# A change to a kernel

A Trainium2 kernel in Tile for eight cores. Each change is traced through the code before it is run; then its result is given, and at the end why.

## The inputs

From the reference program:

~~~python
kernel_name = 'mk_macaron_d1_jaxref_r8_e16eb8'
_drawn_inputs = setup_float32
def setup_float32(seed: int=0):
    np.random.seed(seed)
    _w = jnp.asarray
    def _L0_attn_setup():
        import jax, jax.numpy as jnp
        import numpy as np
        B, S, E, H, G = (2, 256, 256, 16, 4)
        D = E // H
        key = jax.random.key(0)
        ks = jax.random.split(key, 7)
        scale = 1.0 / np.sqrt(E)
        x = jax.random.normal(ks[0], (B, S, E), dtype=jnp.float32)
        Wq = jax.random.normal(ks[1], (H, E, D), dtype=jnp.float32) * scale
        bq = jax.random.normal(ks[2], (H, D), dtype=jnp.float32) * 0.02
        Wk = jax.random.normal(ks[3], (G, E, D), dtype=jnp.float32) * scale
        bk = jax.random.normal(ks[4], (G, D), dtype=jnp.float32) * 0.02
        Wv = jax.random.normal(ks[5], (G, E, D), dtype=jnp.float32) * scale
        bv = jax.random.normal(ks[6], (G, D), dtype=jnp.float32) * 0.02
        return {'x': x, 'Wq': Wq, 'bq': bq, 'Wk': Wk, 'bk': bk, 'Wv': Wv, 'bv': bv}
    _L0_attn_in = _L0_attn_setup()
    def _L0_ffn_setup():
        import jax, jax.numpy as jnp
        import numpy as np
        D_MODEL = 256
        D_EXPERT = 1024
        EPS = 1e-08
        def ternary_quant(w):
            scale = jnp.mean(jnp.abs(w)) + EPS
            q = jnp.clip(jnp.round(w / scale), -1.0, 1.0) * scale
            return w + jax.lax.stop_gradient(q - w)
        key = jax.random.key(0)
        k_x, k_up, k_gate, k_down = jax.random.split(key, 4)
        std_in = 1.0 / np.sqrt(D_MODEL)
        std_exp = 1.0 / np.sqrt(D_EXPERT)
        return {'x': jax.random.normal(k_x, (4, 256, D_MODEL), dtype=jnp.float32), 'W_up': jax.random.normal(k_up, (D_EXPERT, D_MODEL), dtype=jnp.float32) * std_in, 'W_gate': jax.random.normal(k_gate, (D_EXPERT, D_MODEL), dtype=jnp.float32) * std_in, 'W_down': jax.random.normal(k_down, (D_MODEL, D_EXPERT), dtype=jnp.float32) * std_exp}
    _L0_ffn_in = _L0_ffn_setup()
    _d = {'L0_attn_x': _L0_attn_in['x'], 'L0_attn_Wq': _L0_attn_in['Wq'], 'L0_attn_bq': _L0_attn_in['bq'], 'L0_attn_Wk': _L0_attn_in['Wk'], 'L0_attn_bk': _L0_attn_in['bk'], 'L0_attn_Wv': _L0_attn_in['Wv'], 'L0_attn_bv': _L0_attn_in['bv'], 'L0_ffn_W_up': _L0_ffn_in['W_up'], 'L0_ffn_W_gate': _L0_ffn_in['W_gate'], 'L0_ffn_W_down': _L0_ffn_in['W_down']}
    _x0 = _d['L0_attn_x']
    _d['L0_attn_x'] = jax.random.normal(jax.random.fold_in(jax.random.key(0), 1), (16, 256, 256), dtype=_x0.dtype)
    del _x0
    return _d
def setup_float32(seed=0):
    import zlib
    import numpy as np
    out = dict(_drawn_inputs(seed))
    spreads = {}
    factors = {'L0_attn_bq': 8.0, 'L0_attn_bk': 8.0}
    for name, (base, spread) in spreads.items():
        noise = np.random.default_rng([zlib.crc32(name.encode()), seed]).standard_normal(out[name].shape)
        drawn = base * np.exp(spread * noise) if base else spread * noise
        out[name] = jnp.asarray(drawn.astype(out[name].dtype))
    for name, factor in factors.items():
        out[name] = (out[name] * factor).astype(out[name].dtype)
    return out
def setup_inputs():
    return {k: jnp.asarray(v).astype(jnp.bfloat16) for k, v in setup_float32(0).items()}
~~~

## The kernel

This version passes the check below.

~~~python
from contextlib import ExitStack
from concourse import bass, mybir
from concourse.libnrt import (
    PhysicalAddress,
    get_dma_mask_from_physical,
    logical_to_physical_core_id,
)
F32 = mybir.dt.float32
I32 = mybir.dt.int32
BF = mybir.dt.bfloat16
ALU = mybir.AluOpType
ACT = mybir.ActivationFunctionType
AX = mybir.AxisListType
PSUM = bass.MemoryType.PSUM
ET = mybir.EngineType
POOL = ET.Pool
CORES = ("core_a", "core_b", "hbm")
NW = 1024 * 256
NC = 8
WARM = 30
ORDER = """
0g 1g 2g 0c 1c 0d 2c 1d 3c 2d 0n 3c 1n 0q 1q 0s 3d 1s 2n 2q 0p 1s 3n 2s 3q 0n 3s 3s 1p C 0t 2p 0c 1n 3p 1c 0d 1c 2n 1d 2c 3n 2c 3c 2d V 3c 3d
"""
def input_shard_spec():
    return {"L0_attn_x": (CORES, None, None)}
def kernel(tc, ins, outs):
    nc = tc.nc
    x_d = ins["L0_attn_x"]
    out = outs[0]
    with (
        tc.tile_pool(name="const", bufs=1) as cp,
        tc.tile_pool(name="wk", bufs=2) as wk,
        tc.tile_pool(name="ps", bufs=8, space=PSUM) as psp,
        ExitStack() as late,
    ):
        def bank(name="bank"):
            return psp.tile([128, 512], F32, tag="s", name=name)
        x_sb = cp.tile([128, 4, 256], BF, name="x_sb")
        wraw = {nm: cp.tile([128, 2, 1024] if nm != "down" else [128, 8, 256], BF, name=f"w_{nm}")
                for nm in ("up", "gate", "down")}
        def w_half(nm, h):
            return wraw[nm][:, :, 512 * h:512 * h + 512] if nm != "down" else wraw[nm][:, 4 * h:4 * h + 4, :]
        def load_w(nm):
            src = ins[f"L0_ffn_W_{nm}"]
            for h in range(2):
                nc.sync.dma_start_transpose(out=w_half(nm, h), in_=src[512 * h:512 * h + 512, :] if nm != "down"
                                            else src[:, 512 * h:512 * h + 512])
        nc.sync.dma_start(out=x_sb[:], in_=x_d.rearrange("b (h p) d -> p (b h) d", p=128))
        load_w("up")
        load_w("gate")
        load_w("down")
        early = ExitStack()
        early.enter_context(tc.manual_schedule(engines={ET.PE, ET.Activation, ET.DVE, ET.Pool, ET.SP}))
        ident = cp.tile([128, 128], BF, name="ident")
        nc.gpsimd.memset(ident[:], 1.0)
        nc.gpsimd.affine_select(out=ident[:], in_=ident[:], compare_op=ALU.is_equal, fill=0.0,
                                base=0, pattern=[[-1, 128]], channel_multiplier=1)
        hmean = cp.tile([128, 128], F32, name="hmean")
        nc.gpsimd.memset(hmean[:], 0.5 / NW)
        mhalf = cp.tile([128, 4], F32, name="mhalf")
        nc.gpsimd.memset(mhalf[:], -0.5)
        warm = bank()
        for _ in range(WARM):
            nc.tensor.matmul(warm[:, 0:128], lhsT=ident[:], rhs=ident[:], start=True, stop=True)
        dummy = cp.tile([128, 1], F32, name="dummy")
        nc.scalar.activation(out=dummy[:], in_=mhalf[:, 0:1], func=ACT.Silu)
        wq = cp.tile([128, 2, 4, 4, 32], BF, name="wq")
        wkk = cp.tile([128, 2, 4, 32], BF, name="wkk")
        wv = cp.tile([128, 2, 4, 16], BF, name="wv")
        bq = cp.tile([128, 4], BF, name="bq")
        bk = cp.tile([128, 1], BF, name="bk")
        bv = cp.tile([128, 64], BF, name="bv")
        for t in (wq, wkk, bq, bk):
            nc.gpsimd.memset(t[:], 0.0)
        Wq = ins["L0_attn_Wq"].rearrange("(g i) (t p) d -> t p i g d", g=4, p=128)
        Wk = ins["L0_attn_Wk"].rearrange("g (t p) d -> t p g d", p=128)
        Wv = ins["L0_attn_Wv"].rearrange("g (t p) d -> t p g d", p=128)
        for t in range(2):
            for i in range(4):
                nc.sync.dma_start(out=wq[:, t, i, :, 0:16], in_=Wq[t, :, i])
            nc.sync.dma_start(out=wkk[:, t, :, 0:16], in_=Wk[t])
            nc.sync.dma_start(out=wv[:, t], in_=Wv[t])
        bqd = ins["L0_attn_bq"].rearrange("(g i) d -> g d i", g=4)
        for g in range(4):
            nc.sync.dma_start(out=bq[32 * g:32 * g + 16, :], in_=bqd[g])
            nc.sync.dma_start(out=bk[32 * g:32 * g + 16, :], in_=ins["L0_attn_bk"][g, :].unsqueeze(1))
        nc.sync.dma_start(out=bv[:], in_=ins["L0_attn_bv"].rearrange("(o g) d -> o (g d)", o=1).broadcast_to([128, 64]))
        scl = {}
        qT = {}
        half = {}
        def sums(nm, on_dve, hs=(0, 1)):
            if 0 in hs:
                half[nm] = cp.tile([128, 2], F32, name=f"as_{nm}")
            asum = half[nm]
            for h in hs:
                wf = w_half(nm, h)
                if h in on_dve:
                    nc.vector.tensor_reduce(out=asum[:, h:h + 1], in_=wf, op=ALU.add, axis=AX.XY,
                                            apply_absolute_value=True)
                else:
                    junk = wk.tile([128, 1024], BF, tag="junk", bufs=1)
                    nc.scalar.activation(out=junk[:].rearrange("p (a b) -> p a b", a=wf.shape[1]), in_=wf,
                                         func=ACT.Abs, accum_out=asum[:, h:h + 1])
        def threshold(nm):
            asum = half[nm]
            tot = bank()
            for h in range(2):
                nc.tensor.matmul(tot[:, 0:1], lhsT=hmean[:], rhs=asum[:, h:h + 1], start=(h == 0), stop=(h == 1))
            hm = cp.tile([128, 1], F32, name=f"hm_{nm}")
            if nm == "down":
                nc.scalar.copy(out=hm[:], in_=tot[:, 0:1])
            else:
                nc.vector.tensor_copy(out=hm[:], in_=tot[:, 0:1])
            half[nm] = hm
            s = cp.tile([128, 1], F32, name=f"s_{nm}")
            nc.gpsimd.tensor_scalar(out=s[:], in0=hm[:], scalar1=2.0, scalar2=1e-8, op0=ALU.mult, op1=ALU.add)
            scl[nm] = s
            qT[nm] = [cp.tile([128, 2, 512] if nm != "down" else [128, 4, 256], BF, name=f"q_{nm}{h}")
                      for h in range(2)]
        def quant_down():
            hm = half["down"]
            edge = {sgn: cp.tile([128, 1], F32, name=f"edge{sgn}") for sgn in (1, -1)}
            for sgn, e in edge.items():
                nc.gpsimd.tensor_scalar(out=e[:], in0=hm[:], scalar1=0.5e-8, scalar2=sgn * (1 + 2.0 ** -23),
                                        op0=ALU.add, op1=ALU.mult)
            s2 = []
            for sgn, e in edge.items():
                sn = wk.tile([128, 4, 256], BF, tag="sn", bufs=2)
                nc.scalar.activation(out=sn[:], in_=w_half("down", 0), func=ACT.Sign, bias=e[:])
                s2.append(sn)
            nc.gpsimd.tensor_tensor(out=qT["down"][0][:], in0=s2[0][:], in1=s2[1][:], op=ALU.add)
            def rest():
                c2 = []
                for sgn, op in ((1, ALU.is_gt), (-1, ALU.is_lt)):
                    c = wk.tile([128, 4, 256], BF, tag="q" + "ab"[sgn < 0], bufs=3)
                    nc.vector.tensor_scalar(out=c[:], in0=w_half("down", 1), scalar1=edge[sgn][:], scalar2=2.0,
                                            op0=op, op1=ALU.mult)
                    c2.append(c)
                nc.vector.tensor_tensor(out=qT["down"][1][:], in0=c2[0][:], in1=c2[1][:], op=ALU.subtract)
            return rest
        def quant(nm, h, eng):
            hm = half[nm]
            w = w_half(nm, h)
            q = qT[nm][h]
            a = wk.tile(list(q.shape), BF, tag="qa", bufs=3)
            b = wk.tile(list(q.shape), BF, tag="qb", bufs=3)
            nc.vector.tensor_scalar(out=a[:], in0=w, scalar1=hm[:], scalar2=0.5e-8,
                                    op0=ALU.subtract, op1=ALU.is_gt)
            nc.vector.tensor_scalar(out=b[:], in0=w, scalar1=hm[:], scalar2=-0.5e-8,
                                    op0=ALU.add, op1=ALU.is_lt)
            eng.tensor_tensor(out=q[:], in0=a[:], in1=b[:], op=ALU.subtract)
        def stats(src):
            mv = wk.tile([128, 2], F32, tag="mv", bufs=4)
            st = wk.tile([128, 6], F32, tag="st", bufs=4)
            nc.vector.bn_stats(out=st[:], in_=src)
            nc.vector.bn_aggr(out=mv[:], in_=st[:])
            rstd(mv[:, 1:2])
            return mv
        def rstd(v):
            nc.gpsimd.tensor_scalar(out=v, in0=v, scalar1=1e-5, scalar2=None, op0=ALU.add)
            nc.gpsimd.tensor_tensor(out=v, in0=v, in1=mhalf[:, 0:v.shape[1]], op=ALU.pow)
        def normed(src, mv, t):
            xT = wk.tile([128, 2, 128], BF, tag="xT", bufs=6)
            ps = bank(f"T{t}")
            pv = ps[:].bitcast(BF)
            xn = wk.tile([128, 256], BF, tag="xn", bufs=4)
            nc.vector.tensor_scalar(out=xn[:], in0=src, scalar1=mv[:, 0:1],
                                    scalar2=mv[:, 1:2], op0=ALU.subtract, op1=ALU.mult)
            for k in range(2):
                nc.tensor.transpose(pv[:, k * 128:k * 128 + 128], xn[:, k * 128:(k + 1) * 128], ident[:])
            nc.vector.tensor_copy(out=xT[:], in_=pv[:, 0:256].rearrange("p (k t) -> p k t", k=2))
            return xT
        cy = cp.tile([128, 1], F32, name="cy")
        hsu = cp.tile([128, 1], F32, name="hsu")
        mode = ["silu"]
        def ffn(xT, res, dst, t):
            hid = wk.tile([128, 8, 128], BF, tag="hid", bufs=4)
            for eh in range(2):
                pu, pg = bank(f"u{t}"), bank(f"g{t}")
                for p, nm in ((pu, "up"), (pg, "gate")):
                    for e in range(4):
                        for k in range(2):
                            nc.tensor.matmul(p[:, e * 128:(e + 1) * 128],
                                             lhsT=qT[nm][eh][:, k, e * 128:(e + 1) * 128],
                                             rhs=xT[:, k, :], start=(k == 0), stop=(k == 1))
                    if nm == "up":
                        sg = wk.tile([128, 512], BF, tag="sg", bufs=4)
                        if mode[0] == "silu":
                            nc.scalar.activation(out=sg[:], in_=pu[:], func=ACT.Silu, scale=scl["up"][:])
                        else:
                            th = wk.tile([128, 512], BF, tag="th", bufs=4)
                            nc.scalar.activation(out=th[:], in_=pu[:], func=ACT.Tanh, scale=hsu[:])
                            nc.vector.scalar_tensor_tensor(out=sg[:], in0=th[:], scalar=1.0, in1=pu[:],
                                                           op0=ALU.add, op1=ALU.mult)
                        yield
                hv = hid[:, 4 * eh:4 * eh + 4, :].rearrange("p a b -> p (a b)")
                if mode[0] == "silu":
                    nc.vector.tensor_tensor(out=hv, in0=pg[:], in1=sg[:], op=ALU.mult)
                else:
                    nc.vector.scalar_tensor_tensor(out=hv, in0=pg[:], scalar=hsu[:], in1=sg[:],
                                                   op0=ALU.mult, op1=ALU.mult)
                yield
            py = bank(f"d{t}")
            for et in range(8):
                nc.tensor.matmul(py[:, 0:256], lhsT=hid[:, et, :], rhs=qT["down"][et // 4][:, et % 4, :],
                                 start=(et == 0), stop=(et == 7))
            nc.vector.scalar_tensor_tensor(out=dst, in0=py[:, 0:256], scalar=cy[:], in1=res,
                                           op0=ALU.mult, op1=ALU.add)
        QT = [cp.tile([128, 4, 128], BF, name=f"QT{t}") for t in range(4)]
        KT = [cp.tile([128, 128], BF, name=f"KT{t}") for t in range(4)]
        va = [cp.tile([128, 4, 17], BF, name=f"va{t}") for t in range(4)]
        for t in range(4):
            nc.gpsimd.memset(va[t][:, :, 16:17], 1.0)
        def qkv(xT, t):
            pk = bank(f"k{t}")
            for k in range(2):
                nc.tensor.matmul(pk[:, 0:128], lhsT=wkk[:, k].rearrange("p g d -> p (g d)"),
                                 rhs=xT[:, k, :], start=(k == 0), stop=(k == 1))
            for k in range(2):
                nc.tensor.matmul(pk[:, 128:192], lhsT=xT[:, k, :],
                                 rhs=wv[:, k].rearrange("p g d -> p (g d)"),
                                 start=(k == 0), stop=(k == 1))
            nc.vector.tensor_scalar(out=KT[t][:], in0=pk[:, 0:128], scalar1=bk[:], scalar2=None, op0=ALU.add)
            pq = bank(f"q{t}")
            for i in range(4):
                for k in range(2):
                    nc.tensor.matmul(pq[:, i * 128:(i + 1) * 128],
                                     lhsT=wq[:, k, i].rearrange("p g d -> p (g d)"),
                                     rhs=xT[:, k, :], start=(k == 0), stop=(k == 1))
            nc.vector.tensor_tensor(out=QT[t][:], in0=pq[:].rearrange("p (i q) -> p i q", i=4),
                                    in1=bq[:].unsqueeze(2).broadcast_to([128, 4, 128]), op=ALU.add)
            nc.vector.tensor_tensor(out=va[t][:, :, 0:16], in0=pk[:, 128:192].rearrange("p (g d) -> p g d", g=4),
                                    in1=bv[:].rearrange("p (g d) -> p g d", g=4), op=ALU.add)
        def scores(kt, qt):
            P = wk.tile([128, 4, 4, 128], BF, tag="P", bufs=6)
            for g in range(4):
                sl = slice(32 * g, 32 * g + 16)
                p = bank(f"s{kt}{qt}")
                nc.tensor.matmul(p[:], lhsT=KT[kt][sl, :], rhs=QT[qt][sl, :, :], start=True, stop=True)
                nc.scalar.activation(out=P[:, g], in_=p[:].rearrange("p (i q) -> p i q", i=4),
                                     func=ACT.Exp, scale=0.25)
                if kt == qt and g % 2 == 1:
                    o = P[:, g - 1:g + 1]
                    nc.gpsimd.affine_select(out=o, in_=o, compare_op=ALU.is_ge, fill=0.0, base=0,
                                            pattern=[[0, 2], [0, 4], [1, 128]], channel_multiplier=-1)
            return P
        rls = cp.tile([128, 4, 16], F32, name="rls")
        def pv(Ps, t, res, dst):
            po = bank(f"p{t}")
            pov = po[:, 0:272].rearrange("p (h c) -> p h c", h=16)
            for g in range(4):
                for i in range(4):
                    for n, (kt, P) in enumerate(Ps):
                        nc.tensor.matmul(pov[:, 4 * g + i, :], lhsT=P[:, g, i, :], rhs=va[kt][:, g, :],
                                         start=(n == 0), stop=(n == len(Ps) - 1))
            weigh(pov, t, res, dst)
        def weigh(pov, t, res, dst):
            nc.vector.reciprocal(out=rls[:, t, :], in_=pov[:, :, 16])
            on = wk.tile([128, 256], F32, tag="on")
            nc.vector.tensor_tensor(out=on[:].rearrange("p (h c) -> p h c", h=16), in0=pov[:, :, 0:16],
                                    in1=rls[:, t, :].unsqueeze(2).broadcast_to([128, 16, 16]), op=ALU.mult)
            add = nc.gpsimd if t >= 2 else nc.vector
            add.tensor_tensor(out=dst, in0=on[:], in1=res, op=ALU.add)
        x1 = [cp.tile([128, 256], F32, name=f"x1{t}") for t in range(4)]
        x2 = [cp.tile([128, 256], F32, name=f"x2{t}") for t in range(4)]
        yo = [cp.tile([128, 256], BF, name=f"yo{t}") for t in range(4)]
        land = [cp.tile([128, NC - 1, 256], BF, name=f"land{t}") for t in range(4)]
        ov = out.rearrange("(r b) (h p) d -> p r (b h) d", r=NC, p=128)
        for t in land:
            nc.sync.dma_start(out=t[:], in_=ins["L0_ffn_W_up"][0:896, :].rearrange("(r p) d -> p r d", p=128))
        raws = [wk.tile([128, 6], F32, tag="st", bufs=4, name="st") for t in range(4)]
        mv0 = [cp.tile([128, 2, 2], F32, name=f"mv0{b}") for b in range(2)]
        for t in range(4):
            nc.vector.bn_stats(out=raws[t][:], in_=x_sb[:, t, :])
            if t % 2 == 1:
                for h in range(2):
                    nc.vector.bn_aggr(out=mv0[t // 2][:, h, :], in_=raws[t - 1 + h][:])
                rstd(mv0[t // 2][:, :, 1])
        xT = [None] * 4
        xps = {}
        def norm_x(t):
            if t % 2 == 0:
                xps[t // 2] = bank()[:].bitcast(BF)
            xn = wk.tile([128, 256], BF, tag="xn", bufs=4)
            mv = mv0[t // 2]
            nc.vector.tensor_scalar(out=xn[:], in0=x_sb[:, t, :], scalar1=mv[:, t % 2, 0:1],
                                    scalar2=mv[:, t % 2, 1:2], op0=ALU.subtract, op1=ALU.mult)
            for k in range(2):
                nc.tensor.transpose(xps[t // 2][:, t % 2 * 256 + k * 128:t % 2 * 256 + k * 128 + 128],
                                    xn[:, k * 128:(k + 1) * 128], ident[:])
        def evac_x(b, copy):
            xt = cp.tile([128, 2, 2, 128], BF, name=f"xt{b}")
            copy(out=xt[:], in_=xps[b][:, 0:512].rearrange("p (h k t) -> p h k t", h=2, k=2))
            for h in range(2):
                xT[2 * b + h] = xt[:, h]
        def fill(n, rhs):
            for _ in range(n):
                nc.tensor.matmul(warm[:, 0:rhs.shape[-1]], lhsT=ident[:], rhs=rhs, start=True, stop=True)
        sums("up", ())
        sums("gate", ())
        sums("down", ())
        norm_x(0)
        norm_x(1)
        evac_x(0, nc.vector.tensor_copy)
        threshold("up")
        norm_x(2)
        norm_x(3)
        fill(3, wraw["up"][:, 0, 0:512])
        quant("up", 0, nc.vector)
        quant("up", 1, nc.vector)
        evac_x(1, nc.vector.tensor_copy)
        threshold("gate")
        quant("gate", 0, nc.vector)
        first = [ffn(xT[t], x_sb[:, t, :], x1[t][:], t) for t in range(4)]
        next(first[0])
        threshold("down")
        rest = quant_down()
        next(first[1])
        next(first[2])
        nc.gpsimd.tensor_scalar(out=hsu[:], in0=scl["up"][:], scalar1=0.5, scalar2=None, op0=ALU.mult)
        nc.gpsimd.tensor_tensor(out=cy[:], in0=scl["gate"][:], in1=scl["down"][:], op=ALU.mult)
        nc.gpsimd.tensor_scalar(out=cy[:], in0=cy[:], scalar1=0.25, scalar2=None, op0=ALU.mult)
        early.close()
        quant("gate", 1, nc.vector)
        rest()
        def ship(t):
            cc = link[0]
            for arm in tc.SwitchCoreId([POOL]):
                rank = arm.logical % NC
                root = logical_to_physical_core_id(arm.logical % 128 - rank, arm.node_id_4 & 1, trn_type="TRN2")
                if rank == 0:
                    total = 0
                    for r in range(1, NC):
                        ph = logical_to_physical_core_id(arm.logical % 128 + r, arm.node_id_4 & 1, trn_type="TRN2")
                        total += bin(get_dma_mask_from_physical(ph, root)).count("1")
                    cc.wait_entry_barrier(synchronizes=[land[t][:]])
                    cc.wait_inc(cc.sems[t], total, acquire=[land[t][:]])
                else:
                    pa = PhysicalAddress.from_phys(root, node_id=arm.node_id_4)
                    cc.remote_dma(land[t][:, rank - 1, :], yo[t][:], remote_sem=cc.sems[t],
                                  pid=pa.pnc, routing_id=pa.rid,
                                  dma_engine_mask=get_dma_mask_from_physical(arm.pa.phys, root))
            nc.sync.dma_start(out=ov[:, 0, t], in_=yo[t][:])
            nc.sync.dma_start(out=ov[:, 1:NC, t], in_=land[t][:])
        Pt = {}
        def chain(t):
            yield from first[t]
            mv = stats(x1[t][:])
            yield
            xt = normed(x1[t][:], mv, t)
            yield
            qkv(xt, t)
            yield
            kts = range(t, t - t % 2 - 1, -1)
            for kt in kts:
                Pt[kt, t] = scores(kt, t)
                yield
            pv([(kt, Pt[kt, t]) for kt in kts], t, x1[t][:], x2[t][:])
            mv = stats(x2[t][:])
            yield
            xt = normed(x2[t][:], mv, t)
            yield
            yield from ffn(xt, x2[t][:], yo[t][:], t)
            ship(t)
            yield
        votes = cp.tile([16, NC, 4], F32, name="votes")
        flag = cp.tile([16, 1], I32, name="flag")
        def vote():
            lo = wk.tile([128, 64], F32, tag="lo", bufs=1)
            ok = wk.tile([128, 64], F32, tag="ok", bufs=1)
            cnt = wk.tile([128, 1], F32, tag="cnt", bufs=1)
            r = rls[:].rearrange("p t h -> p (t h)")
            nc.vector.tensor_scalar(out=lo[:], in0=r, scalar1=1e-30, scalar2=None, op0=ALU.is_ge)
            nc.vector.tensor_scalar(out=ok[:], in0=r, scalar1=1e20, scalar2=None, op0=ALU.is_le)
            nc.vector.tensor_tensor(out=ok[:], in0=ok[:], in1=lo[:], op=ALU.mult)
            nc.vector.tensor_reduce(out=cnt[:], in_=ok[:], op=ALU.add, axis=AX.X)
            tot = bank()
            nc.tensor.matmul(tot[:, 0:1], lhsT=hmean[:], rhs=cnt[:], start=True, stop=True)
            mine = cp.tile([16, 4], F32, name="mine")
            nc.vector.tensor_scalar(out=mine[:], in0=tot[0:16, 0:1].broadcast_to([16, 4]),
                                    scalar1=(128 * 64 - 0.5) * 0.5 / NW, scalar2=None, op0=ALU.is_lt)
            cc = link[0]
            cc.remote_dma_broadcast_einops(votes[:], mine[:], remote_sem=cc.sems[4], repeat="R p f -> S p R f")
            cc.wait_inc(cc.sems[4], 16, acquire=[votes[:]])
            bad = wk.tile([16, 1], F32, tag="bad", bufs=1)
            nc.vector.tensor_reduce(out=bad[:], in_=votes[:, :, 0], op=ALU.add, axis=AX.X)
            nc.vector.tensor_copy(out=flag[:], in_=bad[:])
        def redo():
            for t in range(4):
                kts = list(range(t - t % 2, t + 1))
                w = len(kts) * 128
                po = bank()
                pov = po[:, 0:272].rearrange("p (h c) -> p h c", h=16)
                for g in range(4):
                    sl = slice(32 * g, 32 * g + 16)
                    sb = wk.tile([128, 4, 256], F32, tag="sb", bufs=1)
                    for ip in range(2):
                        ps = bank()
                        sv = ps[:].rearrange("p (i k) -> p i k", i=2)
                        for i in range(2):
                            for n, kt in enumerate(kts):
                                nc.tensor.matmul(sv[:, i, n * 128:n * 128 + 128], lhsT=QT[t][sl, 2 * ip + i, :],
                                                 rhs=KT[kt][sl, :], start=True, stop=True)
                        nc.vector.tensor_scalar(out=sb[:, 2 * ip:2 * ip + 2, 0:w], in0=sv[:, :, 0:w], scalar1=0.25,
                                                scalar2=None, op0=ALU.mult)
                    dg = sb[:, :, w - 128:w]
                    nc.gpsimd.affine_select(out=dg, in_=dg, compare_op=ALU.is_ge, fill=-3e38, base=0,
                                            pattern=[[0, 4], [-1, 128]], channel_multiplier=1)
                    mx = wk.tile([128, 4], F32, tag="mx", bufs=1)
                    nc.vector.tensor_reduce(out=mx[:], in_=sb[:, :, 0:w], op=ALU.max, axis=AX.X)
                    nc.vector.tensor_scalar(out=mx[:], in0=mx[:], scalar1=-1.0, scalar2=None, op0=ALU.mult)
                    Pq = wk.tile([128, 4, 256], BF, tag="Pq", bufs=1)
                    for i in range(4):
                        nc.scalar.activation(out=Pq[:, i, 0:w], in_=sb[:, i, 0:w], func=ACT.Exp, bias=mx[:, i:i + 1])
                    ptv = bank()[:].bitcast(BF)
                    Pk = wk.tile([128, 8, 128], BF, tag="Pk", bufs=1)
                    m = 4 * len(kts)
                    for i in range(4):
                        for n in range(len(kts)):
                            j = i * len(kts) + n
                            nc.tensor.transpose(ptv[:, j * 128:j * 128 + 128], Pq[:, i, n * 128:n * 128 + 128], ident[:])
                    nc.vector.tensor_copy(out=Pk[:, 0:m, :], in_=ptv[:, 0:m * 128].rearrange("p (m q) -> p m q", m=m))
                    for i in range(4):
                        for n, kt in enumerate(kts):
                            nc.tensor.matmul(pov[:, 4 * g + i, :], lhsT=Pk[:, i * len(kts) + n, :], rhs=va[kt][:, g, :],
                                             start=(n == 0), stop=(n == len(kts) - 1))
                weigh(pov, t, x1[t][:], x2[t][:])
                mv = stats(x2[t][:])
                xt = normed(x2[t][:], mv, t)
                for _ in ffn(xt, x2[t][:], yo[t][:], t):
                    pass
            every = cp.tile([128, NC, 1024], BF, name="every")
            mine = cp.tile([128, 1024], BF, name="again")
            for t in range(4):
                nc.vector.tensor_copy(out=mine[:, 256 * t:256 * t + 256], in_=yo[t][:])
            with tc.collective(replica_groups=[list(range(NC))], shared_outs=[every[:]], sems=1) as ca:
                ca.remote_dma_broadcast_einops(every[:], mine[:], remote_sem=ca.sems[0], repeat="R p f -> S p R f")
                ca.wait_inc(ca.sems[0], 16, acquire=[every[:]])
            for t in range(4):
                nc.sync.dma_start(out=ov[:, :, t], in_=every[:, :, 256 * t:256 * t + 256])
        link = []
        live = [chain(t) for t in range(4)]
        for c in ORDER.split():
            if c == "V":
                vote()
            elif c == "C":
                nc.vector.tensor_copy(out=votes[:].rearrange("p r f -> p (r f)"),
                                      in_=rls[0:16, 0:2, :].rearrange("p t h -> p (t h)"))
                link.append(late.enter_context(
                    tc.collective(replica_groups=[list(range(NC))], shared_outs=[t[:] for t in land] + [votes[:]],
                                  sems=5)))
            else:
                mode[0] = "tanh" if c[1] == "t" else "silu"
                for _ in range(2 if c[1] in "ct" else 1):
                    next(live[int(c[0])])
        late.close()
        bad = nc.values_load(flag[0:1, 0:1], min_val=0, max_val=NC)
        with tc.If(bad > 0):
            mode[0] = "tanh"
            redo()
~~~

## The check

Each version is built for the chip and then run in the instruction-level simulator with its race detector on. The run must end, and the outputs must be finite and agree with the reference within bounds. A version can fail by a data race, a semaphore race, a deadlock, NaN or inf, wrong values, a read of memory that it has not written, or a refusal by the build. The simulator fills memory that was never written with NaN and refuses most reads of bytes that still belong to an earlier tile. Tile gives a tile its slot at its first write; tiles of one tag take their slots in the order in which the code first writes them, while other ready work may be reordered; a deadlock over slots is found when the kernel is built.

## Change 1, to the kernel above

~~~diff
--- before.py
+++ after.py
@@ -157,8 +157,7 @@
             rstd(mv[:, 1:2])
             return mv
         def rstd(v):
-            nc.gpsimd.tensor_scalar(out=v, in0=v, scalar1=1e-5, scalar2=None, op0=ALU.add)
-            nc.gpsimd.tensor_tensor(out=v, in0=v, in1=mhalf[:, 0:v.shape[1]], op=ALU.pow)
+            nc.gpsimd.tensor_scalar(out=v, in0=v, scalar1=1e-5, scalar2=-0.5, op0=ALU.add, op1=ALU.pow)
         def normed(src, mv, t):
             xT = wk.tile([128, 2, 128], BF, tag="xT", bufs=6)
             ps = bank(f"T{t}")
~~~

### Trace

1. One hunk, in `rstd(v)`. Two Pool instructions on `v` become one: `tensor_scalar` with `scalar1=1e-5`, `scalar2=-0.5`, `op0=ALU.add`, `op1=ALU.pow`. It touches the variance columns of `mv` (tag `mv`, bufs=4) and `mv0`, and drops the read of `mhalf`. No pool tag, PSUM bank, declared semaphore or shape changes.

2. Does the arithmetic stay the same? Before: v becomes v + 1e-5, then v ** mhalf, with `mhalf` filled by `nc.gpsimd.memset(mhalf[:], -0.5)`. After: (v + 1e-5) ** -0.5. For v = 1.0 both give about 0.999995; for v = 0 both give about 316.2. The operand order follows `scl`, where mult by 2.0 and then add of 1e-8 uses scalar1 before scalar2. The base is a variance plus 1e-5, so it is positive and pow yields no NaN. The values agree.

3. Which shapes reach the instruction? First trips: t = 1 and t = 3 in the raw loop call `rstd(mv0[t // 2][:, :, 1])`. `mv0` is [128, 2, 2], so this is [128, 2] with a step of two fp32, 8 bytes. Middle and last trips: `stats` passes `mv[:, 1:2]`, [128, 1], for x1, x2 and the redo. Output and input are the same view, element for element, in fp32 SBUF. An element is read before its own result is written, with no shift between source and destination, so the in-place form is sound.

4. Who writes v first? `bn_aggr` on the Vector engine writes mean and variance into `mv` or `mv0`; Pool then reads the variance column. That cross-engine edge is derived from the access to the same tile and remains. The consumer, `tensor_scalar` in `normed` and `norm_x`, reads `mv[:, 1:2]` or `mv[:, t % 2, 1:2]`, now from the single Pool write. No moved or unwritten read appears.

5. Does the removed instruction carry a needed wait? It waited on the first Pool write of v and on the memset of `mhalf`. Both producers are on Pool, and the consumers now wait on the fused write. `mhalf` keeps a reader, `dummy`'s Silu, whose dependency on the memset is its own. Nothing loses its order.

6. Can the schedule or slots deadlock? In the manual section Pool loses one instruction per `rstd` call; its neighbours there are the preceding fills and, later, `threshold`'s `tensor_scalar`. The relative order of the rest is kept. Tag `mv` has four slots and its tiles are allocated and first written exactly as before, by `bn_aggr`. No new cycle forms.

7. Is the new operand legal on Pool? The engine and memory fit: SBUF only, while the Trainium skill's PSUM page bars GpSimd from PSUM. The immediates are numbers and two-op `tensor_scalar` on Pool already builds, as in `s`, `edge` and `sn`'s edges, but always with mult and add. The open point is `pow` as a `tensor_scalar` op on Pool. The code has pow only as `tensor_tensor`, with an exponent tile `mhalf` widened to [128, 4] so that `mhalf[:, 0:v.shape[1]]` supplies an exponent for every column. The Trainium skill does not say which ALU ops Pool accepts in the scalar form.

8. What do the printed lines say about that point? The two-instruction form fuses its add with nothing, `scalar2=None`, and keeps a separate constant tile for a fixed exponent, while every other pair of scalar ops on Pool that suits one instruction is fused, except the `cy` product. That construction is what a restriction on scalar pow would produce, though it does not prove one. A refusal here would arise at the build, before any value is computed.

9. Forecast: steps 2 to 6 close values, order, writes and slots, so no race, hang or wrong number is expected. The riskiest new access is Pool's scalar `pow` on the variance column; the in-place view is safe, but no printed line confirms the op in this form. A build refusal of that instruction is the likeliest failure, met first and on every schedule, and it is rated slightly above a pass.

Verdict before the run: the build refuses it (chance of passing: 45 in 100).

### Result

The version was refused by the build.

~~~text
AssertionError: tensor_scalar on nc.gpsimd: op0=add and op1=pow must each be one of bypass, add, subtract, mult, max, min, is_equal, is_gt, is_ge, is_le, is_lt, the Pool engine's TENSOR_SCALAR op set (neuron-cc: NCC_IXCG966 "Instruction engine check failed (Pool)"; a bit-vector op pair is a Vector-engine-only form there, NCC_IBIR766). not_equal and the bit-vector ops run on nc.vector.tensor_scalar; divide, pow, mod and abs_max on neither engine's tensor_scalar
~~~

## Why change 1 failed

Another version passed the same check. Against the failing version:

~~~diff
--- before.py
+++ after.py
@@ -19,7 +19,7 @@
 NC = 8
 WARM = 30
 ORDER = """
-0g 1g 2g 0c 1c 0d 2c 1d 3c 2d 0n 3c 1n 0q 1q 0s 3d 1s 2n 2q 0p 1s 3n 2s 3q 0n 3s 3s 1p C 0t 2p 0c 1n 3p 1c 0d 1c 2n 1d 2c 3n 2c 3c 2d V 3c 3d
+0g 1g 2g 0c 1c 0d 2c 1d 3c 2d 0n 3c 1n 0q 1q 0s 3d 1s 2n 2q 0p 1s 3n 2s 3q 0n 3s 3s 1p C 0t 1n 0c 2p 1c 3p 0d 1c 2n 1d 2c 3n 2c 3c 2d V 3c 3d
 """
 def input_shard_spec():
     return {"L0_attn_x": (CORES, None, None)}
@@ -157,7 +157,8 @@
             rstd(mv[:, 1:2])
             return mv
         def rstd(v):
-            nc.gpsimd.tensor_scalar(out=v, in0=v, scalar1=1e-5, scalar2=-0.5, op0=ALU.add, op1=ALU.pow)
+            nc.gpsimd.tensor_scalar(out=v, in0=v, scalar1=1e-5, scalar2=None, op0=ALU.add)
+            nc.gpsimd.tensor_tensor(out=v, in0=v, in1=mhalf[:, 0:v.shape[1]], op=ALU.pow)
         def normed(src, mv, t):
             xT = wk.tile([128, 2, 128], BF, tag="xT", bufs=6)
             ps = bank(f"T{t}")
~~~

The changed line in `rstd` issues `nc.gpsimd.tensor_scalar(..., scalar2=-0.5, op0=ALU.add, op1=ALU.pow)`. The message states the rule that decides the case: each op of a Pool `tensor_scalar` must be one of bypass, add, subtract, mult, max, min and the five listed comparisons. `ALU.add` is in that set and `ALU.pow` is not, so an assertion stops the build. The message adds that pow runs on neither engine's `tensor_scalar`, so the engine choice is not the point.

Shapes, values and order play no part. The first call met in the code is `rstd(mv0[t // 2][:, :, 1])` at t = 1, and every other call carries the same op pair.

The repair restores a `tensor_scalar` with `scalar2=None` for the add, and `nc.gpsimd.tensor_tensor(out=v, in0=v, in1=mhalf[:, 0:v.shape[1]], op=ALU.pow)` for the power. Pow then enters through the tensor form, which builds in the kernel that passed, with the exponent read from the `mhalf` tile. That removes the refused instruction and computes the same value, so it is a cure. The diff also reorders entries of `ORDER`; that plays no part, since the kernel printed first passes with the old `ORDER` and these two lines.

On a chip. The build refuses this version, so no program exists and nothing reaches a chip.

The trace in hindsight. The forecast was right, and for the right cause. Step 7 decided it: it isolated pow as a scalar-form op on Pool, and step 8 read the `mhalf` tile as the sign of a restriction. Both rested on inference, since no skill page lists Pool's `tensor_scalar` ops; the message settles that doubt.

Step 7's "but always with mult and add" holds in either order: `s` has mult then add, while `edge` uses `op0=ALU.add, op1=ALU.mult`. Its "`sn`'s edges" names no further instruction: `sn` is written by a ScalarE Sign activation, whose bias is the `edge` tile already listed.

Step 8's "every other pair of scalar ops on Pool that suits one instruction is fused" stands: `s` and `edge` are fused, and the excepted `cy` lines are a product of two tiles followed by a scaling.

To carry over. When two Pool instructions are fused into one two-op `tensor_scalar`, check each ALU op against that instruction's own op set: pow built here as a `tensor_tensor` op and was refused as a `tensor_scalar` op.
